# Raw-Bass pairwise feature-interaction kernel: five-engine pipeline with counted semaphores, PE transposes, packed Gram products and batched triangle extraction

A Trainium2 kernel in raw Bass, reviewed for correctness before it was run.

## The reference

~~~python
import numpy as np
import jax
import jax.numpy as jnp
def _softmax(x, axis=-1):
    return jax.nn.softmax(x, axis=axis)
def _gelu(x):
    return jax.nn.gelu(x, approximate=True)
def _silu(x):
    return jax.nn.silu(x)
def _sigmoid(x):
    return jax.nn.sigmoid(x)
def _layernorm(x, axis=-1, eps=1e-05):
    m = jnp.mean(x, axis=axis, keepdims=True)
    v = jnp.var(x, axis=axis, keepdims=True)
    return (x - m) / jnp.sqrt(v + eps)
def _scatter_add(tgt, idx, src, axis=0):
    return tgt.at[idx].add(src)
def _segment_sum(src, seg, n):
    return jax.ops.segment_sum(src, seg, n)
kernel_name = 'mk_rec_standalone_d1_rec_r8_b642ab'
def setup_inputs(seed: int=0):
    np.random.seed(seed)
    _w = jnp.asarray
    def _rec_inputs():
        import jax
        import jax.numpy as jnp
        _rk = jax.random.key(seed)
        r_embeddings = 8.78143e-05 + 1.00007 * jax.random.normal(jax.random.fold_in(_rk, 1), (2048, 27, 128), jnp.float32)
        return r_embeddings
    r_embeddings = _rec_inputs()
    def _L0_rec_setup():
        import jax, jax.numpy as jnp
        import numpy as np
        NUM_FEATURES = 27
        FEATURE_DIM = 128
        BATCH = 2048
        _TRIU_I, _TRIU_J = np.triu_indices(NUM_FEATURES, k=1)
        key = jax.random.key(seed)
        embeddings = jax.random.normal(key, (BATCH, NUM_FEATURES, FEATURE_DIM), dtype=jnp.float32)
        return {'embeddings': embeddings}
    _L0_rec_all = _L0_rec_setup()
    _L0_rec_in = {k: v for k, v in _L0_rec_all.items() if k in ()}
    del _L0_rec_all
    return {'r_embeddings': r_embeddings}
def reference(r_embeddings):
    import jax
    import jax.numpy as jnp
    def _L0_rec_ref(embeddings):
        import jax, jax.numpy as jnp
        import numpy as np
        NUM_FEATURES = 27
        FEATURE_DIM = 128
        BATCH = 2048
        _TRIU_I, _TRIU_J = np.triu_indices(NUM_FEATURES, k=1)
        B = embeddings.shape[0]
        interactions = jnp.einsum('bfd,bgd->bfg', embeddings, embeddings)
        flat_interactions = interactions[:, _TRIU_I, _TRIU_J]
        flat_embeddings = embeddings.reshape(B, -1)
        return jnp.concatenate([flat_embeddings, flat_interactions], axis=1)
    y = _L0_rec_ref(r_embeddings)
    return y
_drawn_inputs = setup_inputs
def setup_inputs(seed=0):
    import zlib
    import numpy as np
    out = dict(_drawn_inputs(seed))
    spreads = {}
    factors = {}
    for name, (base, spread) in spreads.items():
        noise = np.random.default_rng([zlib.crc32(name.encode()), seed]).standard_normal(out[name].shape)
        drawn = base * np.exp(spread * noise) if base else spread * noise
        out[name] = jnp.asarray(drawn.astype(out[name].dtype))
    for name, factor in factors.items():
        out[name] = (out[name] * factor).astype(out[name].dtype)
    return out
~~~

## The kernel

A first version; none has passed the check yet.

For each 128-row batch tile the kernel passes the embeddings straight through to the output. It also transposes every feature on the tensor engine so that the feature dimension lies on partitions. One matmul then covers four batch rows, and only the diagonal 32-row blocks of each product are kept. After four tiles the collected blocks are transposed again, so that the strict upper triangle can be packed contiguously and stored with one DMA per supertile. Vector and scalar engines share PSUM evacuation, and the stages overlap through two-slot buffers and monotone semaphores whose targets are affine in the loop counter.

~~~python
from contextlib import ExitStack
import concourse.bass as bass
from concourse import mybir
F32 = mybir.dt.float32
ALU = mybir.AluOpType
P = 128
QUAD = 32
GROUP = P // QUAD
TILES_PER_SUPER = 4
BANK = 512
def build(nc, x, out):
    batches, feats, dim = x.shape
    assert dim == P and feats <= QUAD and batches % (P * TILES_PER_SUPER) == 0
    flat = feats * dim
    n_pairs = feats * (feats - 1) // 2
    firsts = feats - 1
    supers = batches // (P * TILES_PER_SUPER)
    assert supers >= 2
    groups = P // GROUP
    units = 4
    gram_unit = groups // units
    assert gram_unit * P == 2 * BANK
    tr_cut = [(feats * u + units - 1) // units for u in range(units + 1)]
    turn_cut = [(firsts * u + units - 1) // units for u in range(units + 1)]
    pair_at = [f * firsts - f * (f - 1) // 2 for f in range(feats)]
    fills = TILES_PER_SUPER * units + units
    with ExitStack() as ctx:
        def sb(name, shape):
            return ctx.enter_context(nc.sbuf_tensor(name, shape, F32))
        def sem(name):
            return ctx.enter_context(nc.semaphore(name))
        ident = sb("ident", [P, P])
        tile_x = [sb(f"tile_x{s}", [P, feats, dim]) for s in range(TILES_PER_SUPER)]
        xT = [sb(f"xT{s}", [P, P, QUAD]) for s in range(2)]
        gram = sb("gram", [P, TILES_PER_SUPER * groups, firsts])
        pairs = sb("pairs", [P, GROUP, n_pairs])
        tr_ps = [ctx.enter_context(nc.psum_tensor(f"tr_ps{s}", [P, 2, BANK // P, P], F32)) for s in range(2)]
        gram_ps = [ctx.enter_context(nc.psum_tensor(f"gram_ps{s}", [P, gram_unit, P], F32)) for s in range(2)]
        ident_zero = sem("ident_zero")
        consts_ready = sem("consts_ready")
        first_chunk = [sem(f"first_chunk{u}") for u in range(units)]
        x_loaded = [sem(f"x_loaded{s}") for s in range(TILES_PER_SUPER)]
        x_stored = [sem(f"x_stored{s}") for s in range(TILES_PER_SUPER)]
        tr_filled = sem("tr_filled")
        tr_copied = [sem(f"tr_copied{s}") for s in range(2)]
        gram_filled = sem("gram_filled")
        gram_copied = [sem(f"gram_copied{s}") for s in range(2)]
        pairs_stored = sem("pairs_stored")
        def rows(ap, tile):
            return ap[bass.ds(tile * P, P)]
        def halves(u):
            f0, f1 = tr_cut[u], tr_cut[u + 1]
            mid = f0 + (f1 - f0) // 2
            return (f0, mid), (mid, f1)
        def tr_fill(i, pos):
            return pos % 2, fills // 2 * i + pos // 2
        def turn_pos(final):
            return TILES_PER_SUPER * units if final else fills + 1
        block = ctx.enter_context(nc.Block())
        @block.sync
        def _(sp):
            def load(tile, slot):
                sp.dma_start(tile_x[slot][:], rows(x, tile)).then_inc(x_loaded[slot], 16)
            def store(tile, slot):
                dst = rows(out, tile)[:, 0:flat].rearrange("p (f d) -> p f d", f=feats)
                sp.dma_start(dst, tile_x[slot][:]).then_inc(x_stored[slot], 16)
            for u in range(units):
                f0, f1 = tr_cut[u], tr_cut[u + 1]
                sp.dma_start(tile_x[0][:, f0:f1, :], x[0:P, f0:f1, :]).then_inc(first_chunk[u], 16)
            for s in range(1, TILES_PER_SUPER):
                load(s, s)
            for u in range(units):
                sp.wait_ge(first_chunk[u], 16)
            store(0, 0)
            with sp.Fori(0, supers - 1) as i:
                for m in range(1, TILES_PER_SUPER + 1):
                    slot, before = m % TILES_PER_SUPER, m - 1
                    sp.wait_ge(x_loaded[slot], 16 * i + 16)
                    store(4 * i + m, slot)
                    sp.wait_ge(tr_filled, fills * i + 4 * before + 4)
                    sp.wait_ge(x_stored[before], 16 * i + 16)
                    load(4 * i + m + 3, before)
            for m in range(1, TILES_PER_SUPER):
                sp.wait_ge(x_loaded[m], 16 * supers)
                store(4 * (supers - 1) + m, m)
            for s in range(TILES_PER_SUPER):
                sp.wait_ge(x_stored[s], 16 * supers)
        @block.gpsimd
        def _(pool):
            nc.gpsimd.memset(ident[:], 0.0).then_inc(ident_zero, 1)
            pool.wait_ge(ident_zero, 1)
            nc.gpsimd.affine_select(out=ident[:], in_=ident[:], compare_op=ALU.not_equal, fill=1.0, base=0,
                                    pattern=[[-1, P]], channel_multiplier=1).then_inc(consts_ready, 1)
            for s in range(2):
                nc.gpsimd.memset(xT[s][:, :, feats:QUAD], 0.0).then_inc(consts_ready, 1)
            def store_pairs(i, final):
                for u in (units - 2, units - 1):
                    slot, uses = tr_fill(i, turn_pos(final) + u)
                    pool.wait_ge(tr_copied[slot], 2 * (uses + 1))
                dst = out[bass.ds(i * (P * TILES_PER_SUPER), P * TILES_PER_SUPER)]
                dst = dst.rearrange("(t b) n -> t b n", b=GROUP)[:, :, flat:flat + n_pairs]
                pool.dma_start(dst, pairs[:]).then_inc(pairs_stored, 16)
            with pool.Fori(0, supers - 1) as i:
                store_pairs(i, False)
            store_pairs(supers - 1, True)
            pool.wait_ge(pairs_stored, 16 * supers)
        @block.tensor
        def _(pe):
            def transpose_unit(i, m, u):
                slot, uses = tr_fill(i, 4 * m + u)
                s = m % TILES_PER_SUPER
                pe.wait_ge(tr_copied[slot], 2 * uses)
                for half, (f0, f1) in enumerate(halves(u)):
                    for f in range(f0, f1):
                        last = nc.tensor.transpose(tr_ps[slot][:, half, f - f0, :], tile_x[s][:, f, :], ident[:])
                last.then_inc(tr_filled, 1)
            def gram_products(i, m, u):
                slot = u % 2
                pe.wait_ge(gram_copied[slot], 2 * (2 * (4 * i + m) + u // 2))
                src = xT[m % 2]
                for q in range(gram_unit):
                    b0 = (u * gram_unit + q) * GROUP
                    four = src[:, b0:b0 + GROUP, :]
                    last = nc.tensor.matmul(gram_ps[slot][:, q, 0:GROUP * firsts],
                                            four.rearrange("p b f -> p (b f)"), four[:, :, 0:firsts],
                                            start=True, stop=True)
                last.then_inc(gram_filled, 1)
            def wait_xT(i, m):
                for u in (units - 2, units - 1):
                    slot, uses = tr_fill(i, 4 * m + u)
                    pe.wait_ge(tr_copied[slot], 2 * (uses + 1))
            def turn_unit(i, u, final):
                slot, uses = tr_fill(i, turn_pos(final) + u)
                pe.wait_ge(tr_copied[slot], 2 * uses)
                for f in range(turn_cut[u], turn_cut[u + 1]):
                    n = f - turn_cut[u]
                    last = nc.tensor.transpose(tr_ps[slot][:, n // 4, n % 4, :], gram[:, :, f], ident[:])
                last.then_inc(tr_filled, 1)
            def supertile(i, final):
                for m in range(TILES_PER_SUPER):
                    for u in range(units):
                        if (m, u) != (0, 0):
                            if u == 0:
                                wait_xT(i, m)
                            gram_products(i, m, u)
                        ahead, v = m + 1 + (u + 1) // units, (u + 1) % units
                        if final and ahead >= TILES_PER_SUPER:
                            continue
                        if v == 0:
                            s = ahead % TILES_PER_SUPER
                            arrived = 16 * (ahead // TILES_PER_SUPER) + (0 if s == 0 else 16)
                            pe.wait_ge(x_loaded[s], 16 * i + arrived)
                        transpose_unit(i, ahead, v)
                if not final:
                    wait_xT(i, TILES_PER_SUPER)
                    gram_products(i, TILES_PER_SUPER, 0)
                for slot in range(2):
                    pe.wait_ge(gram_copied[slot], 2 * (2 * TILES_PER_SUPER * (i + 1)))
                for u in range(units):
                    turn_unit(i, u, final)
            pe.wait_ge(consts_ready, 3)
            for u in range(units):
                pe.wait_ge(first_chunk[u], 16)
                transpose_unit(0, 0, u)
            pe.wait_ge(x_loaded[1], 16)
            transpose_unit(0, 1, 0)
            wait_xT(0, 0)
            gram_products(0, 0, 0)
            with pe.Fori(0, supers - 1) as i:
                supertile(i, False)
            supertile(supers - 1, True)
        def copy_program(eng, copy, me):
            quads = (2 * me, 2 * me + 1)
            def copy_transposes(i, m, u):
                slot, _ = tr_fill(i, 4 * m + u)
                if u == 0 and not (isinstance(i, int) and 4 * i + m < 2):
                    eng.wait_ge(gram_filled, 16 * i + 4 * m - 4)
                eng.wait_ge(tr_filled, fills * i + 4 * m + u + 1)
                f0, f1 = halves(u)[me]
                copy(xT[m % 2][:, :, f0:f1],
                     tr_ps[slot][:, me, 0:f1 - f0, :].rearrange("p f b -> p b f")).then_inc(tr_copied[slot], 1)
            def copy_blocks(i, m, u):
                slot = u % 2
                eng.wait_ge(gram_filled, 16 * i + 4 * m + u + 1)
                t0 = (m % TILES_PER_SUPER) * groups + u * gram_unit
                for b in quads:
                    part = slice(b * QUAD, (b + 1) * QUAD)
                    last = copy(gram[part, t0:t0 + gram_unit, :],
                                gram_ps[slot][part, :, b * firsts:(b + 1) * firsts])
                last.then_inc(gram_copied[slot], 1)
            def copy_turns(i, u, final):
                slot, _ = tr_fill(i, turn_pos(final) + u)
                if u == 0:
                    eng.wait_ge(pairs_stored, 16 * i)
                eng.wait_ge(tr_filled, fills * i + turn_pos(final) + u + 1)
                mine = [f for f in range(turn_cut[u], turn_cut[u + 1]) if (f - turn_cut[u]) // 4 == me]
                for f in mine:
                    n = f - turn_cut[u]
                    src = tr_ps[slot][:, n // 4, n % 4, :].rearrange("p (b g) -> p b g", b=GROUP)
                    last = copy(pairs[:, :, pair_at[f]:pair_at[f] + firsts - f], src[:, :, f + 1:feats])
                last.then_inc(tr_copied[slot], 1)
            return copy_transposes, copy_blocks, copy_turns
        def run_copies(eng, copy, me):
            copy_transposes, copy_blocks, copy_turns = copy_program(eng, copy, me)
            def supertile(i, final):
                for m in range(TILES_PER_SUPER):
                    for u in range(units):
                        if (m, u) != (0, 0):
                            copy_blocks(i, m, u)
                        ahead, v = m + 1 + (u + 1) // units, (u + 1) % units
                        if final and ahead >= TILES_PER_SUPER:
                            continue
                        copy_transposes(i, ahead, v)
                for u in range(units):
                    copy_turns(i, u, final)
                if not final:
                    copy_blocks(i, TILES_PER_SUPER, 0)
            for u in range(units):
                copy_transposes(0, 0, u)
            copy_transposes(0, 1, 0)
            copy_blocks(0, 0, 0)
            with eng.Fori(0, supers - 1) as i:
                supertile(i, False)
            supertile(supers - 1, True)
        @block.vector
        def _(dve):
            run_copies(dve, nc.vector.tensor_copy, 0)
        @block.scalar
        def _(act):
            run_copies(act, nc.scalar.copy, 1)
def kernel(r_embeddings):
    import numpy as np
    import concourse.bacc as bacc
    from concourse.bass_utils import run_bass_kernel_spmd
    x = np.ascontiguousarray(r_embeddings)
    batches, feats, dim = x.shape
    width = feats * dim + feats * (feats - 1) // 2
    nc = bacc.Bacc("TRN2", target_bir_lowering=False, num_devices=1)
    x_dram = nc.dram_tensor("in_x_dram", x.shape, mybir.dt.from_np(x.dtype), kind="ExternalInput").ap()
    out_dram = nc.dram_tensor("out_dram", (batches, width), F32, kind="ExternalOutput").ap()
    build(nc, x_dram, out_dram)
    result = run_bass_kernel_spmd(nc, [{"in_x_dram": x}], core_ids=[0])
    return result.results[0]["out_dram"]
~~~

## The check

The check is the build for the chip, then a run in the instruction-level simulator with its race detector on. The run must end, and the outputs must be finite and agree with the reference within bounds. The ways it can end:

A. it passes
B. a data race: two accesses to the same memory (SBUF, PSUM or DRAM) that nothing orders, a PSUM bank conflict among them
C. a semaphore race: a wait that different increments can meet, or an increment or clear that is not ordered with a wait and can change what the wait sees
D. deadlock or hang: instructions wait on each other for ever, whether the build finds the cycle, the simulator stops, or the run times out
E. NaN or inf turns up in an output or on the way
F. wrong values: finite, but they differ from the reference by more than the check allows
G. a read of memory that was never written or still holds another tile's data, or an access out of bounds
H. the build refuses the kernel: no space, an operand or instruction that the hardware rules do not allow, or a check of the builder such as low-precision accumulation
I. the chip stops the program with an error

## The review, before the run

With 2048×27×128 inputs there are `supers` = 4, `fills` = 20, `tr_cut` = 0,7,14,21,27 and `turn_cut` = 0,7,13,20,26. Each half-unit holds at most four transposes, which is one bank. PSUM use is 2×2 banks for `tr_ps` plus 2×2 for `gram_ps`, so all eight are taken. SBUF use is about 108 KB per partition.

**Fill numbering (`tr_fill`).** This is the riskiest arithmetic.
- The prologue makes fills 0–4. A non-final trip makes positions 5–20, then turns at `fills + 1` = 21–24, and the next trip's position 5 is global 25.
- The final trip makes 5–15 and turns at 16–19, for 80 fills in total.
- Uses agree with the numbering: position 21 in slot 1 expects 10i+10 earlier odd fills, and that many exist. Position 24 expects 10i+12 even fills, also right.
- Tile 0 of a later supertile sits at positions 16–19 of the previous trip. `wait_xT(i, 0)` is called only in the prologue, so no stale formula is used.

**Shared counters `tr_copied` and `gram_copied`.** Both DVE and ACT increment them. A target of `2 * uses` cannot be met by one engine running ahead, because the next fill of that slot itself waited for both. Pool's wait in `store_pairs` has the same protection. For `gram_copied[0]`, `gram_products(i, 4, 0)` refills the slot before the pre-turn wait, but it already waited for 16(i+1).

**`xT`.**
- Writers wait `gram_filled` ≥ 16i+4m−4, which is the last product of tile m−2, the previous user of that parity.
- The reader waits for units 2 and 3 in both slots.
- Padding columns 27–31 are zeroed, and PE waits `consts_ready` ≥ 3, all three Pool increments.
- DVE, ACT and Pool write disjoint bytes.

**`gram`.** Turns start after both counters reach 16(i+1). `copy_blocks(i, TILES_PER_SUPER, 0)` overwrites columns 0–7 only after each engine has waited in `copy_turns` for the fourth turn's `tr_filled`.

**`pairs`.** Writers wait `pairs_stored` ≥ 16i. Pool waits for the last two turn units in both slots. At most one store is in flight.

**`tile_x`.**
- A reload waits for the tile's transposes and for `x_stored[before]` ≥ 16i+16.
- Slot 0 counts only tiles 4, 8 and 12 in `x_loaded`. PE's `arrived` gives 16i+16 for ahead=4 and 16i+32 for ahead=5, both correct.
- The last load is tile 15, and every `x_stored` ends at 64.
- SP's wait for `before` = 0 is over-strict, since it includes three turns of the previous supertile. Those turns need nothing that SP has yet to issue.

**Deadlock.** The copy engines run turns before `copy_blocks(i, 4, 0)`, while PE runs that product before the turns. PE's pre-turn wait needs only blocks through (i,3,3), and fill 20 is copied before the turns, so both sides advance.

**PSUM banks.** PE writes only a slot that has been released. For transposes and turns, DVE and ACT read different banks. For `gram_ps` they read the same banks in different 32-partition quadrants, which the Trainium skill's PSUM page permits. A detector keyed by whole bank would object. Each matmul is a closed group with `start=True, stop=True`; per that page, a start clears bits and not neighbouring data.

**Layout.** Partition b·32+f and column b·26+g give the diagonal block. After the turn, `src[:, :, f + 1:feats]` goes to `pair_at[f]`, matching triu order (0, 26, 51, …). The store row is 512i+4t+b. The two output column ranges are disjoint.

**Numerics.** Everything is fp32, and the transposes are against an identity.

**Least trust.** The two-producer semaphores and the same-bank DVE/ACT reads deserve the least trust, because both rest on how finely the detector reasons. Next is builder acceptance of a 3-D moving operand `four[:, :, 0:firsts]` against a flat 104-column output, and of the many register-valued waits.

Chances: A 66%, B 9%, C 6%, D 4%, E 1%, F 3%, G 2%, H 8%, I 1%.

Forecast: A

## The result

The version passed the check.

## Why

A single passing run is shown, with no earlier try and no run with a part removed. The account below therefore rests on the code. Each broken variant is reasoned and was not run.

**Fill numbering.** Sharing `tr_ps` between tile transposes and turns is the hardest count.
- In a non-final trip the tile fills sit at positions 5 to 20 of `fills * i`.
- The turns start at `return TILES_PER_SUPER * units if final else fills + 1`, so they occupy 21 to 24. The next trip's position 5 is global 25 of the old one, with no gap or overlap.
- The final trip skips tiles ahead, so its fills stop at 15 and its turns take 16 to 19.
- With `fills // 2 * i + pos // 2`, position 24 expects 10i+12 earlier fills of slot 0, which is what exists.
- Had the non-final value been `fills`, the first turn would have claimed slot 0, which PE had just filled with the unit at position 20. It would have waited for a count that does not include that unit's copies, so PE could overwrite unread data.

**Two producers on one semaphore.** DVE and ACT each add one to `tr_copied[slot]`. `pe.wait_ge(tr_copied[slot], 2 * uses)` can be met only when both have finished, because PE does not refill the slot before that and neither engine can copy a fill that does not exist. With a target one lower, one engine's copy could release a slot the other is still reading.

**`gram` reuse across the trip boundary.** In PE's code, `gram_products(i, TILES_PER_SUPER, 0)` comes first, then the pre-turn wait, then the turns. In the copy engines' code, `copy_turns` comes before `copy_blocks(i, TILES_PER_SUPER, 0)`.
- The early product goes only to `gram_ps[0]`. Its copy into `gram` columns 0 to 7 comes after the engine has waited for the fourth turn's `tr_filled`. With the copy placed before the turns, it would race with PE's reads of `gram`.
- The pre-turn wait asks for `2 * (2 * TILES_PER_SUPER * (i + 1))`, which is 16(i+1) and does not include that early product. Two more on slot 0 would make PE wait for a copy that sits behind turns PE has not yet issued, which is a deadlock.

**`xT`.** `eng.wait_ge(gram_filled, 16 * i + 4 * m - 4)` holds a rewrite until the last product of tile m−2. Columns 27 to 31 enter the stationary operand, and `pe.wait_ge(consts_ready, 3)` covers their zeroing. Without those memsets, and with the wait's target lowered to match, PE would read unwritten memory.

**`tile_x`.** Each reload waits for the transposes and for `x_stored[before]`. Slot 0's first tile arrives on `first_chunk`, and `(0 if s == 0 else 16)` corrects for that. A flat 16 would ask for 16i+32 at ahead=4. That load waits for a store of tile 4i+4 and for later fills, so PE would stall.

**`gram_ps`.** DVE reads partitions 0 to 63 and ACT 64 to 127 of the same two banks. The run ended with no objection to this. The build accepted the 3-D moving operand and the register-valued waits.

The evidence does not settle how finely the detector treats a bank, how close the outputs came to the bounds, or whether any wait is redundant. After the first trip, SP's wait for `before` = 0 counts one fill of the next tile and three turns more than it needs, so at least that one is stricter than necessary.

## On a chip

No chip run is shown. Same-bank reads by DVE and ACT in different quadrants should be clean, since the Trainium skill's PSUM page reports such pairs running without a collision on trn2. Real timing, and the output values a chip would give, remain open.

## The review in hindsight

The forecast was right. The step that decided it was giving every `tr_ps` fill a global number and showing that positions 5 to 20, turns 21 to 24 and the next trip's 25 join up. The final trip's turns at 16 to 19 then bring the total to 80. The argument that one engine cannot meet `2 * uses` alone closed the semaphore question, the order of `copy_turns` before `copy_blocks(i, TILES_PER_SUPER, 0)` closed the overwrite, and the pre-turn wait's target, which leaves out the early product, closed the deadlock.

One step was left unargued. `copy_blocks` and `copy_turns` issue several copies and attach the increment only to `last`. The review took that signal to cover the earlier copies without saying why. They are on the same engine, whose queue the skill describes as strict FIFO; that gives their order but does not by itself say when the earlier writes land. PE's units rest on `last` in the same way. The run raised no objection.

The open doubts it listed, the same-bank reads by quadrant and the builder's acceptance of the operands, were reasonable to keep at small chances. Both turned out harmless here.

## What to carry to other kernels

When one buffer ring serves two kinds of work, number every fill globally over the prologue, one steady trip, the trip boundary and the final trip, and compare each wait target with that list. When two engines increment one semaphore, check that neither can run a turn ahead, so that the full count needs both. Where work for the next trip is started early, compare its place in the producer's code with its place in the consumer's. For two engines reading one PSUM bank with nothing that orders the reads, check that their partitions fall in different 32-partition quadrants.
